# A change to a kernel

A Trainium2 kernel in raw Bass for eight cores. Each change is traced through the code before it is run; then its result is given, and at the end why.

## The inputs

From the reference program:

~~~python
kernel_name = 'mk_adaln_d1_jaxref_r4_1bcd97'
_drawn_inputs = setup_inputs
def setup_inputs(seed: int=0):
    np.random.seed(seed)
    _w = jnp.asarray
    def _L0_attn_setup():
        import jax, jax.numpy as jnp
        import numpy as np
        B, T, K, H = (2, 512, 256, 16)
        key = jax.random.key(seed)
        ks = jax.random.split(key, 9)
        sc = 0.02
        return {'x': jax.random.normal(ks[0], (B, T, K), dtype=jnp.float32), 'Wq_w': jax.random.normal(ks[1], (K, K), dtype=jnp.float32) * sc, 'Wq_b': jax.random.normal(ks[2], (K,), dtype=jnp.float32) * sc, 'Wk_w': jax.random.normal(ks[3], (K, K), dtype=jnp.float32) * sc, 'Wk_b': jax.random.normal(ks[4], (K,), dtype=jnp.float32) * sc, 'Wv_w': jax.random.normal(ks[5], (K, K), dtype=jnp.float32) * sc, 'Wv_b': jax.random.normal(ks[6], (K,), dtype=jnp.float32) * sc, 'Wo_w': jax.random.normal(ks[7], (K, K), dtype=jnp.float32) * sc, 'Wo_b': jax.random.normal(ks[8], (K,), dtype=jnp.float32) * sc}
    _L0_attn_in = _L0_attn_setup()
    def _L0_ffn_setup():
        import jax, jax.numpy as jnp
        import numpy as np
        E = 8
        K = 2
        D = 256
        B, N = (4, 1024)
        DC = 128
        key = jax.random.key(seed)
        ks = jax.random.split(key, 6)
        x = jax.random.normal(ks[0], (B, N, D), jnp.float32)
        cond = jax.random.normal(ks[1], (B, N, DC), jnp.float32)
        mask = jnp.ones((B, N), jnp.float32)
        W_shared = jax.random.normal(ks[2], (D, D), jnp.float32) * 0.02
        W_expert = jax.random.normal(ks[3], (D, D), jnp.float32) * 0.02
        W_gate = jax.random.normal(ks[4], (D, E - 1), jnp.float32) * 0.02
        bias = jnp.zeros((D,), jnp.float32)
        return dict(x=x, cond=cond, mask=mask, W_shared=W_shared, W_expert=W_expert, W_gate=W_gate, bias=bias)
    _L0_ffn_in = _L0_ffn_setup()
    _L0_c = _w((lambda *s: np.random.randn(*s).astype(np.float32) * 0.05)(4, 256))
    _L0_wmod = _w((lambda *s: np.random.randn(*s).astype(np.float32) * 0.05)(256, 6 * 256) * 256 ** (-0.5))
    _d = {'L0_attn_x': _L0_attn_in['x'], 'L0_attn_Wq_w': _L0_attn_in['Wq_w'], 'L0_attn_Wq_b': _L0_attn_in['Wq_b'], 'L0_attn_Wk_w': _L0_attn_in['Wk_w'], 'L0_attn_Wk_b': _L0_attn_in['Wk_b'], 'L0_attn_Wv_w': _L0_attn_in['Wv_w'], 'L0_attn_Wv_b': _L0_attn_in['Wv_b'], 'L0_attn_Wo_w': _L0_attn_in['Wo_w'], 'L0_attn_Wo_b': _L0_attn_in['Wo_b'], 'L0_ffn_cond': _L0_ffn_in['cond'], 'L0_ffn_mask': _L0_ffn_in['mask'], 'L0_ffn_W_shared': _L0_ffn_in['W_shared'], 'L0_ffn_W_expert': _L0_ffn_in['W_expert'], 'L0_ffn_W_gate': _L0_ffn_in['W_gate'], 'L0_ffn_bias': _L0_ffn_in['bias'], 'L0_c': _L0_c, 'L0_wmod': _L0_wmod}
    _x0 = _d['L0_attn_x']
    _d['L0_attn_x'] = jax.random.normal(jax.random.fold_in(jax.random.key(seed), 1), (4, 1024, 256), dtype=_x0.dtype)
    del _x0
    return _d
def setup_inputs(seed=0):
    import zlib
    import numpy as np
    out = dict(_drawn_inputs(seed))
    spreads = {'L0_ffn_bias': (0.0, 0.31)}
    factors = {'L0_attn_Wq_w': 8.0,
     'L0_attn_Wq_b': 8.0,
     'L0_attn_Wk_w': 8.0,
     'L0_attn_Wk_b': 8.0,
     'L0_attn_Wv_w': 8.0,
     'L0_attn_Wv_b': 8.0,
     'L0_attn_Wo_w': 8.0,
     'L0_attn_Wo_b': 8.0,
     'L0_ffn_W_gate': 8.0}
    for name, (base, spread) in spreads.items():
        noise = np.random.default_rng([zlib.crc32(name.encode()), seed]).standard_normal(out[name].shape)
        drawn = base * np.exp(spread * noise) if base else spread * noise
        out[name] = jnp.asarray(drawn.astype(out[name].dtype))
    for name, factor in factors.items():
        out[name] = (out[name] * factor).astype(out[name].dtype)
    return out
~~~

## The kernel

This version passes the check below. Parts that the changes do not touch are left out, as marked.

~~~python
from contextlib import ExitStack
import concourse.bass as bass
from concourse import mybir
from concourse.alu_op_type import AluOpType as ALU
ACT = mybir.ActivationFunctionType
AX = mybir.AxisListType
F32 = mybir.dt.float32
BF16 = mybir.dt.bfloat16
P = 128
CORES = 8
B, T, D = 4, 1024, 256
SHARE = CORES // B
OWN = T // SHARE
H, DH = 16, 16
KT = D // P
NJ = T // P
XN = 2
OT = P // SHARE
NI = OWN // P
NC = 2
CJ, CI = NJ // NC, NI // NC
CK, CQ = T // NC, OWN // NC
BANK = 512
HG = 4
NG = H // HG
GROUPS = NC * NG
HT = H // KT
E_GATE = 7
LN_EPS = 1e-5
GATE_FLOOR = 0.25
SCORE_SCALE = 1.0 / D ** 0.5
MASKED = -1.0e38
NPARTS = 3
Q_PARTS = (1, 2, 0, 0, 0, 1)
K_PARTS = (0, 0, 0, 1, 2, 1)
ROWS = DH * len(Q_PARTS)
M_ROW = ROWS
MROWS = NPARTS
QB = 64
K_ROW = M_ROW + MROWS
ALL_ROWS = K_ROW + OWN // QB
TAIL = ALL_ROWS - ROWS
MOD_SA, MOD_CA, MOD_GA, MOD_SB, MOD_CB, MOD_GB = range(6)
def key_blocks():
    tiles = [[] for _ in range(NC)]
    for i in range(NI):
        seen = (i + 1) * 2 * P
        for piece, key0 in enumerate(range(0, seen, BANK)):
            keys = min(BANK, seen - key0)
            heads = BANK // keys
            tiles[i // CI] += [(i, piece, h, heads, key0, keys) for h in range(0, HG, heads)]
    return tiles
MAX_TILES = key_blocks()
PIECES = 1 + max(x[1] for c in MAX_TILES for x in c)
UNITS = [(c, t, j, max(0, OT * j - CQ * c), CQ - max(0, OT * j - CQ * c), j >= CJ * c)
         for c in range(NC) for t in range(NG) for j in range(CJ * (c + 1))]
NU = len(UNITS)
FIRST_UNIT = {g: next(u for u, x in enumerate(UNITS) if NG * x[0] + x[1] == g) for g in range(GROUPS)}
LAST_UNIT = {g: max(u for u, x in enumerate(UNITS) if NG * x[0] + x[1] == g) for g in range(GROUPS)}
NP_BUF = 4
FILL = (17, 5, 1, 3, 8, 1, 1, 12)
M_STEPS = 5
QK_ORDER = (("k", 0), ("q", 0), ("k", 1), ("q", 1))
def group(c, t):
    return NG * c + t
def masked_before(u):
    return sum(x[5] for x in UNITS[:u + 1])
ORDER = """
fill 0, silu, tails, stats 0, norm 0 0, rstd 0 0, store 0 0 0, copy_tails, spread, modc 0, h 0 0, h 0 1, part 0 0 1,
    part 0 0 2, store 0 0 1, store 0 0 2, store 0 1 0, part 0 1 1, store 0 1 1, store 0 1 2, fill 1,
    fill 2, part 0 1 2, part 0 2 1, stats 1, qk 0 0, rstd 0 1, qk 0 1, qk 0 2, part 0 2 2,
    norm 0 1, late, store 0 2 0, qk 0 3, store 0 3 0, store 0 2 1, part 0 3 1, store 0 2 2, gbc, v 0 0,
    v 0 1, modc 1, h 1 0, h 1 1, part 0 3 2, store 0 3 1, score 0 0 0, score 0 1 0, score 0 0 1, qk 1 0, v 1 0,
    store 0 3 2, store 1 0 0, store 1 0 1, qk 1 1, score 0 0 2, score 0 0 3, score 0 1 1,
    score 0 0 4, store 1 0 2, store 1 1 0, score 0 0 5, score 0 1 2, split 0 0 0, store 1 1 1, part 1 0 1, qk 1 3,
    part 1 0 2, part 1 1 1, bvo, qk 1 2, store 1 1 2, m 0 0, split 0 0 1, store 1 3 0, split 0 0 2, part 1 1 2,
    split 0 0 3, split 0 0 4, part 1 2 1, score 0 1 3, score 0 1 4, score 0 1 5, v 1 1, split 0 1 0,
    split 0 1 1,
attend 0, split 0 1 2, split 0 1 3, split 0 1 4, score 0 2 0, score 0 2 1, store 1 2 0, store 1 2 1,
attend 1, store 1 2 2, score 0 2 2, score 0 2 3,
attend 2, score 0 2 4, part 1 2 2,
attend 3, score 0 2 5, split 0 2 0, store 1 3 1, split 0 2 1, weigh 0, m 0 1, weigh 1, score 0 3 0, score 0 3 1,
    split 0 2 2, split 0 2 3, part 1 3 1,
# ... lines 84 to 135 left out
PLAN = [tuple(int(x) if x.isdigit() else x for x in step.split()) for step in ORDER.replace("\n", " ").split(",")]
TAKERS = {"modc": "dve", "bvo": "dve", "gbc": "act", "h": "act", "v": "act", "score": "dve", "m": "act", "turn": "dve",
          "wo": "dve", "gate": "act", "ffn": "dve"}
def taker(tile):
    if tile[0] == "h":
        return "dve" if tile[1:] == (0, 1) else "act"
    if tile[0] in ("on", "h2"):
        return "act" if tile[1] < CI else ("act", "dve")[(tile[1] if tile[0] == "on" else tile[2]) % 2]
    if tile[0] == "qk":
        return "dve" if tile[1] == 0 else "act"
    return TAKERS[tile[0]]
TILES = [x for x in PLAN if x[0] in ("qk", "on", "h2") or x[0] in TAKERS]
TILE_AT = {x: n for n, x in enumerate(TILES)}
LAST_I = NI - CI
def taken_by(tile):
    what, *arg = tile
    if what == "gate":
        return ("gsoft", *arg)
    if what == "wo" and LAST_I <= arg[0]:
        return ("bias", arg[0])
    if what == "ffn":
        return ("base", arg[0]) if arg[1] == 0 else ("finish", arg[0])
    return ("part", *arg, 1) if what == "qk" and arg[0] == 0 else tile
TAKE_AT = {x: PLAN.index(taken_by(x)) for x in TILES}
TAKEN = {x: sum(taker(y) == taker(x) and TAKE_AT[y] <= TAKE_AT[x] for y in TILES) for x in TILES}
NX, NT = 3, 3
def banks():
    first, last = PLAN.index(("attend", 0)), PLAN.index(("weigh", NU - 1))
    bank, before, held, in_scores, turn = {}, {}, {}, {}, {"first": 0, "beside": 0, "last": 0}
    kept = {("wo", LAST_I, KT - 1): NX + NT, ("wo", NI - 1, KT - 1): NX + NT - 1}
    for x in TILES:
        when = "first" if PLAN.index(x) < first else "beside" if PLAN.index(x) < last else "last"
# ... lines 168 to 174 left out
BANK_OF, BANK_BEFORE, IN_SCORES = banks()
def adaln_block(nc, x, xo, c_t, wmod, wq_t, wk_t, wv_t, wo_t, wse_t, wgate, bqkv_t, rows, drop_key, out):
    with ExitStack() as ctx:
        def sb(name, shape, dt=F32):
            return ctx.enter_context(nc.sbuf_tensor(name, shape, dt))
        def pb(name, shape, dt=F32):
            return ctx.enter_context(nc.psum_tensor(name, shape, dt))
        def sem(name):
            return ctx.enter_context(nc.semaphore(name))
# ... lines 184 to 199 left out
        silu = sb("silu", [P, KT])
        silu_b = sb("silu_b", [P, KT, P])
        modc = sb("modc", [P, 2, 2, KT])
# ... lines 203 to 208 left out
        drop = sb("drop", [P, 1])
        k_tail = sb("k_tail", [P, T], BF16)
        q_tail = sb("q_tail", [P, OWN], BF16)
# ... lines 212 to 215 left out
        stats = [sb("ln0_st", [P, NJ, 6]), sb("ln1_st", [P, NI, 6])]
        mv = [sb("ln0_mv_", [P, NJ, 2]), sb("ln1_mv_", [P, NI, 2])]
        ve = [sb("ln0_ve", [P, NJ]), sb("ln1_ve", [P, NI])]
        rstd = [sb("ln0_rs", [P, NJ]), sb("ln1_rs", [P, NI])]
# ... lines 220 to 223 left out
        qs = sb("qs", [ALL_ROWS, NC, H, CQ], BF16)
        ks = sb("ks", [ALL_ROWS, H, T], BF16)
# ... lines 226 to 232 left out
        on = sb("on", [P, NI, H, DH])
# ... lines 234 to 240 left out
        score = sb("score", [P, NI, 8])
# ... lines 242 to 253 left out
                                          for n in range(NT + 1)]
        spare = work.pop()
        work.append(ps_o[:, :])
        x_loaded = [sem(f"x_loaded{n}") for n in range(NJ // XN)]
        c_loaded = sem("c_loaded")
        wm_loaded = [sem(f"wm_loaded{n}") for n in range(2)]
        wk_loaded = sem("wk_loaded")
        wq_loaded = sem("wq_loaded")
        wv_loaded = sem("wv_loaded")
        tails_copied = sem("tails_copied")
        bv_spread = sem("bv_spread")
        tail_step = sem("tail_step")
        drop_loaded = sem("drop_loaded")
        late_loaded = sem("late_loaded")
        pool_const = sem("pool_const")
        dve_const = sem("dve_const")
        silu_step = sem("silu_step")
        mod_step = sem("mod_step")
        gate_step = sem("gate_step")
        scaled = sem("scaled")
        tile_mm = sem("tile_mm")
# ... lines 275 to 294 left out
        LATE = 5
        SCALED = 5
        def tile_wait(engine, tile):
            engine.wait_ge(tile_mm, TILE_AT[tile] + 1)
        def taken(engine, tile):
            engine.wait_ge(tile_dve if taker(tile) == "dve" else tile_act, TAKEN[tile])
        def bank_of(tile):
            return work[BANK_OF[tile]]
        block = ctx.enter_context(nc.Block())
        @block.sync
        def _(sp):
            def store(c, n, part):
                which, mt = QK_ORDER[n]
                heads = slice(mt * HT, (mt + 1) * HT)
                sp.wait_ge(part_ready[c][part], n + 1)
                for r, x in enumerate(K_PARTS if which == "k" else Q_PARTS):
                    if x == part:
                        rows_to = slice(r, ROWS, len(Q_PARTS))
                        to = ks[rows_to, heads, c * CK:(c + 1) * CK] if which == "k" else qs[rows_to, c, heads, :]
                        sp.dma_start(to, parts[c][n][:, part, :]).then_inc(stacked[c][n], 16)
            def store_out(i):
                taken(sp, ("ffn", i, 1))
                sp.dma_start(out[i * P:(i + 1) * P, :], res[:, i, :]).then_inc(out_stored, 16)
            def late_loads():
                sp.dma_start(bob_bc[:, :, :].rearrange("p n d -> p (n d)"), rows.to_broadcast([P, 2 * D])
                               ).then_inc(late_loaded, 16)
                sp.dma_start(wo[:, :, :], wo_t.rearrange("(k p) n -> p k n", p=P)).then_inc(late_loaded, 16)
                sp.dma_start(wse[:, :, :, :], wse_t.rearrange("(k p) (e n) -> p k e n", p=P, e=2)
                               ).then_inc(late_loaded, 16)
                sp.dma_start(wg[:, :, :], wgate.rearrange("(k p) n -> p k n", p=P)).then_inc(late_loaded, 16)
                sp.dma_start(x1[:, :, :], xo.rearrange("(i p) d -> p i d", p=P)).then_inc(late_loaded, 16)
            def load_x(j):
                sp.dma_start(xs[:, j:j + XN, :], x[j * P:(j + XN) * P, :].rearrange("(j p) d -> p j d", p=P)
                             ).then_inc(x_loaded[j // XN], 16)
# ... lines 329 to 336 left out
            for n in range(CJ, NJ, XN):
                load_x(n)
            sp.dma_start(drop[M_ROW:ALL_ROWS, :], drop_key).then_inc(drop_loaded, 16)
            sp.dma_start(wv[:, :, :], wv_t.rearrange("(k p) n -> p k n", p=P)).then_inc(wv_loaded, 16)
            for m, n in ((MOD_GA, 1), (MOD_SB, 3)):
# ... lines 342 to 351 left out
        def _(pool):
            def consts():
                pool.memset(nhalf[:, :], -0.5).then_inc(pool_const, 1)
                pool.memset(ident[:, :], 0.0).then_inc(pool_const, 1)
                pool.memset(ident_b[:, :], 0.0).then_inc(pool_const, 1)
                pool.memset(mask_b[:, :], 0.0).then_inc(pool_const, 1)
                pool.wait_ge(pool_const, 4)
                for m in (ident, ident_b):
                    pool.affine_select(out=m[:, :], in_=m[:, :], compare_op=ALU.not_equal, fill=1.0, base=0,
                                       pattern=[[-1, P]], channel_multiplier=1).then_inc(pool_const, 1)
                pool.affine_select(out=mask_b[:, :], in_=mask_b[:, :], compare_op=ALU.is_ge, fill=MASKED, base=1,
                                   pattern=[[-1, 2 * P]], channel_multiplier=2).then_inc(pool_const, 1)
                pool.memset(v[:, :, :, DH:DH + 1], 1.0).then_inc(pool_const, 1)
            def rstd_of(s, c):
                n = 1 if s else CJ
                rows_of = slice(n * c, n * c + n)
                pool.wait_ge(ln_mv[s][c], n)
                pool.tensor_scalar(ve[s][:, rows_of], mv[s][:, rows_of, 1], LN_EPS, None, ALU.add
                                   ).then_inc(ln_rstd[s][c], 1)
                pool.wait_ge(ln_rstd[s][c], 1)
                for i in range(n * c, n * c + n, XN):
                    some = slice(i, i + min(n, XN))
                    pool.tensor_tensor(rstd[s][:, some], ve[s][:, some], nhalf[:, 0:min(n, XN)],
                                       ALU.pow).then_inc(ln_rstd[s][c], 1)
            def rest_of(n):
                taken(pool, ("qk", 1, n))
                pool.wait_ge(part_ready[1][0], n + 1)
                pool.wait_ge(part_ready[0][2], n + 1)
                pool.tensor_tensor(rest[n][:, :], stage[n][:, :], parts[1][n][:, 0, :],
                                   ALU.subtract).then_inc(rest_ready, 1)
            def third_part(n):
                pool.wait_ge(part_ready[1][1], n + 1)
                pool.tensor_tensor(parts[1][n][:, 2, :], rest[n][:, :], parts[1][n][:, 1, :],
                                   ALU.subtract).then_inc(part_ready[1][2], 1)
            def gates():
                taken(pool, ("gbc",))
                pool.tensor_scalar(gsign[:, :, :], gate_bc[:, :, :], 0.0, 2.0, ALU.is_ge, ALU.mult).then_inc(gate_step, 1)
                pool.wait_ge(gate_step, 1)
                pool.tensor_scalar(gsign[:, :, :], gsign[:, :, :], 1.0, None, ALU.subtract).then_inc(gate_step, 1)
                pool.wait_ge(gate_step, 2)
                pool.tensor_tensor(gabs[:, :, :], gate_bc[:, :, :], gsign[:, :, :], ALU.mult).then_inc(gate_step, 1)
                pool.wait_ge(gate_step, 3)
                pool.tensor_scalar(gabs[:, :, :], gabs[:, :, :], GATE_FLOOR, None, ALU.max).then_inc(gate_step, 1)
                pool.wait_ge(gate_step, 4)
                pool.tensor_tensor(gate_bc[:, :, :], gsign[:, :, :], gabs[:, :, :], ALU.mult).then_inc(gate_step, 1)
            def scale(n):
# ... lines 398 to 404 left out
                elif n == 1:
                    for k in range(KT):
                        pool.tensor_tensor(wse_g[:, k, :, :], wse[:, k, :, :],
                                           gate_bc[:, 1:2, :].to_broadcast([P, 2, D]), ALU.mult).then_inc(scaled, 1)
                else:
                    pool.wait_ge(scaled, 1)
# ... lines 411 to 413 left out
                                           ALU.add).then_inc(wo_biased, 1)
            def add_bias(i):
                pool.wait_ge(xn_ready[1][i], 1)
                pool.tensor_tensor(x1[:, i, :], x1[:, i, :], gbias[:, 1, :], ALU.add).then_inc(ffn_biased, 1)
            def mask_unit(u):
                pool.wait_ge(exp_done, u + 1)
                pr = probs[u % NP_BUF][:, :, 0:OT]
                pool.affine_select(out=pr, in_=pr, compare_op=ALU.is_ge, fill=0.0, base=1,
                                   pattern=[[0, HG], [2, OT]], channel_multiplier=-1).then_inc(mask_done, 1)
            def tails():
                keys = SHARE * QB
                pool.wait_ge(dve_const, 5)
                pool.affine_select(out=q_tail[:, :], in_=q_tail[:, :], compare_op=ALU.is_ge, fill=0.0,
                                   base=QB - QB * K_ROW - 1, pattern=[[-1, OWN]], channel_multiplier=QB).then_inc(tail_step, 1)
                pool.affine_select(out=k_tail[:, :], in_=k_tail[:, :], compare_op=ALU.is_ge, fill=0.0,
                                   base=keys * K_ROW - keys, pattern=[[1, T]], channel_multiplier=-keys).then_inc(tail_step, 1)
                pool.wait_ge(tail_step, 2)
                pool.affine_select(out=k_tail[:, :], in_=k_tail[:, :], compare_op=ALU.is_ge, fill=0.0,
                                   base=2 * keys - 1 - keys * K_ROW, pattern=[[-1, T]], channel_multiplier=keys
                                   ).then_inc(tail_step, 1)
            def copy_tails():
                pool.wait_ge(tail_step, 3)
                pool.affine_select(out=k_tail[:, :], in_=k_tail[:, :], compare_op=ALU.is_ge, fill=1.0, base=-K_ROW,
                                   pattern=[[0, T]], channel_multiplier=1).then_inc(tail_step, 1)
                pool.wait_ge(drop_loaded, 16)
                pool.wait_ge(tail_step, 4)
                pool.tensor_copy(k_tail[M_ROW:ALL_ROWS, 1:2], drop[M_ROW:ALL_ROWS, :]).then_inc(tail_step, 1)
                pool.wait_ge(tail_step, 5)
                pool.dma_start(ks[M_ROW:ALL_ROWS, :, :], k_tail[M_ROW:ALL_ROWS, :].rearrange("p (o n) -> p o n", o=1)
                               .to_broadcast([TAIL, H, T])).then_inc(tails_copied, 16)
                for c in range(NC):
                    pool.dma_start(qs[M_ROW:ALL_ROWS, c, :, :],
                                   q_tail[M_ROW:ALL_ROWS, c * CQ:(c + 1) * CQ].rearrange("p (o n) -> p o n", o=1)
                                   .to_broadcast([TAIL, H, CQ])).then_inc(tails_copied, 16)
            consts()
            for what, *arg in PLAN:
                if what == "tails":
                    tails()
                elif what == "copy_tails":
                    copy_tails()
                elif what == "rstd":
                    rstd_of(*arg)
                elif what == "part" and arg[0] == 1:
                    (rest_of if arg[2] == 1 else third_part)(arg[1])
                elif what == "gbc":
                    gates()
                elif what == "scale":
                    scale(*arg)
                elif what == "norm" and arg[0] == 1 and arg[1] < LAST_I:
# ... lines 463 to 471 left out
        def _(act):
            def modulate(c, k):
                if (c, k) == (0, 0):
                    act.wait_ge(mod_step, 1)
                    taken(act, ("modc", 0))
                tile_wait(act, ("h", c, k))
                act.activation(ht[:, k, c * CK:(c + 1) * CK], bank_of(("h", c, k)), ACT.Identity,
                               bias=modc[:, 0, 0, k:k + 1], scale=modc[:, 0, 1, k:k + 1]).then_inc(tile_act, 1)
            def modulate2(i, k):
                if i == 0:
                    act.wait_ge(mod_step, 2)
                    taken(act, ("modc", 1))
                tile_wait(act, ("h2", i, k))
                act.activation(ht2[:, k, i * P:(i + 1) * P], bank_of(("h2", i, k))[:, 0:P], ACT.Identity,
                               bias=modc[:, 1, 0, k:k + 1], scale=modc[:, 1, 1, k:k + 1]).then_inc(tile_act, 1)
            def first_part(c, n):
                which, mt = QK_ORDER[n]
                bias = bqk[:, 0 if which == "q" else 1, mt:mt + 1]
                tile_wait(act, ("qk", c, n))
                wide = CK if which == "k" else CQ
                bank = bank_of(("qk", c, n))[:, 0:wide]
                act.activation(parts[c][n][:, 0, :], bank, ACT.Identity, bias=bias).then_inc(part_ready[c][0], 1)
                if c == 1:
                    act.activation(stage[n][:, :], bank, ACT.Identity, bias=bias).then_inc(tile_act, 1)
            def second_part(n):
                act.wait_ge(rest_ready, n + 1)
                act.activation(parts[1][n][:, 1, :], rest[n][:, :], ACT.Copy).then_inc(part_ready[1][1], 1)
            def values(c, n):
                tile_wait(act, ("v", c, n))
                if (c, n) == (0, 0):
                    act.wait_ge(pool_const, 8)
                j = CJ * c + 2 * n
                act.activation(v[:, j:j + 2, :, 0:DH], bank_of(("v", c, n)).rearrange("p (j h d) -> p j h d", j=2, d=DH),
                               ACT.Copy).then_inc(tile_act, 1)
            def exps(u):
                c, t, j, first, width, masked = UNITS[u]
                if u >= NP_BUF:
                    act.wait_ge(pv_done, u - NP_BUF + 1)
                act.wait_ge(st_mm, u + 1)
                act.activation(probs[u % NP_BUF][:, :, 0:width], ps_t[u % 2][:, :, 0:width], ACT.Exp,
                               scale=SCORE_SCALE).then_inc(exp_done, 1)
            def maxima_rows(c, t):
                tile_wait(act, ("m", c, t))
                act.activation(qs[M_ROW:M_ROW + MROWS, c, HG * t:HG * (t + 1), :].rearrange("p h n -> p (h n)"),
                               bank_of(("m", c, t)).bitcast(BF16)[M_ROW:M_ROW + MROWS, :], ACT.Copy).then_inc(tile_act, 1)
            def group_out(g):
                act.wait_ge(pv_done, LAST_UNIT[g] + 1)
                if g >= 2:
                    tile_wait(act, ("turn", (g - 2) // NG, (g - 2) % NG))
                act.activation(ot[:, g % 2, :], ps_o[:, 0:CQ], ACT.Copy).then_inc(po_evac, 1)
            act.wait_ge(c_loaded, 16)
            act.activation(ect[:, :], ct[:, :], ACT.Exp, scale=-1.0).then_inc(silu_step, 1)
            for what, *arg in PLAN:
                if what == "h" and taker((what, *arg)) == "act":
                    modulate(*arg)
                elif what == "h2" and taker((what, *arg)) == "act":
                    modulate2(*arg)
                elif what == "qk":
                    first_part(*arg)
                elif what == "part" and arg[0] == 1 and arg[2] == 1:
                    second_part(arg[1])
                elif what == "v":
                    values(*arg)
                elif what == "gbc":
                    tile_wait(act, ("gbc",))
                    act.activation(gate_bc[:, :, :].rearrange("p e d -> p (e d)"), bank_of(("gbc",)),
                                   ACT.Copy).then_inc(tile_act, 1)
                elif what == "m":
                    maxima_rows(*arg)
# ... lines 541 to 546 left out
                elif what == "on" and taker((what, *arg)) == "act":
                    i, k = arg
                    tile_wait(act, ("on", i, k))
                    act.activation(ont[:, i, k, :], bank_of(("on", i, k))[:, 0:P], ACT.Copy).then_inc(tile_act, 1)
                elif what == "gsoft":
                    i, = arg
# ... lines 553 to 556 left out
        def _(dve):
            def statistics(s, src, i, c):
                dve.bn_stats(stats[s][:, i, :], src).then_inc(ln_stats[s][c], 1)
            def rows_of(i):
                return x1[:, i, :] if i < LAST_I else bank_of(("wo", i, KT - 1))[:, 0:D]
            def add_bias(i):
                dve.wait_ge(xn_ready[1][i], 1)
                dve.tensor_tensor(x1[:, i, :], rows_of(i), gbias[:, 1, :], ALU.add).then_inc(tile_dve, 1)
            def aggregate(s, c):
                n = 1 if s else CJ
                dve.wait_ge(ln_stats[s][c], n)
                for i in range(n * c, n * c + n):
                    dve.bn_aggr(mv[s][:, i, :], stats[s][:, i, :]).then_inc(ln_mv[s][c], 1)
            def normalise(s, c):
                n = 1 if s else CJ
                for i in range(n * c, n * c + n):
                    dve.wait_ge(ln_rstd[s][c], 2 + (i - n * c) // XN)
                    dve.tensor_scalar((xn2 if s else xn)[:, i, :], rows_of(i) if s else xs[:, i, :], mv[s][:, i, 0:1],
                                      rstd[s][:, i:i + 1], ALU.subtract, ALU.mult).then_inc(xn_ready[s][c], 1)
            def first_norm(c):
                for i in range(CJ * c, CJ * c + CJ):
                    dve.wait_ge(x_loaded[i // XN], 16)
                    statistics(0, xs[:, i, :], i, c)
                aggregate(0, c)
            def modulation(half):
                tile_wait(dve, ("modc", half))
                bank = bank_of(("modc", half))
                dve.tensor_copy(modc[:, half, 0, :], bank[:, 0:KT]).then_inc(mod_step, 1)
                dve.tensor_scalar(modc[:, half, 1, :], bank[:, KT:2 * KT], 1.0, None, ALU.add).then_inc(tile_dve, 1)
            def modulate2(i, k):
                tile_wait(dve, ("h2", i, k))
                taken(dve, ("modc", 1))
                dve.wait_ge(mod_step, 2)
                dve.tensor_scalar(ht2[:, k, i * P:(i + 1) * P], bank_of(("h2", i, k))[:, 0:P], modc[:, 1, 1, k:k + 1],
                                  modc[:, 1, 0, k:k + 1], ALU.mult, ALU.add).then_inc(tile_dve, 1)
            def modulate(c, k):
                tile_wait(dve, ("h", c, k))
                taken(dve, ("modc", 0))
                dve.wait_ge(mod_step, 1)
                dve.tensor_scalar(ht[:, k, c * CK:(c + 1) * CK], bank_of(("h", c, k)), modc[:, 0, 1, k:k + 1],
                                  modc[:, 0, 0, k:k + 1], ALU.mult, ALU.add).then_inc(tile_dve, 1)
            def parts_of(n, part):
                which, mt = QK_ORDER[n]
                to = parts[0][n]
# ... lines 601 to 604 left out
                    dve.scalar_tensor_tensor(out=rest[n][:, :], in0=bank_of(("qk", 0, n))[:, 0:wide], scalar=bias,
                                             in1=to[:, 0, :], op0=ALU.add, op1=ALU.subtract).then_inc(tile_dve, 1)
# ... lines 607 to 612 left out
            def maximum(c, t, k):
                i, piece, h0, heads, key0, keys = MAX_TILES[c][k]
                tile_wait(dve, ("score", c, t, k))
                dve.tensor_reduce(mpart[:, t % 2, h0:h0 + heads, i - CI * c, piece],
                                  bank_of(("score", c, t, k))[:, 0:heads * keys].rearrange("p (h n) -> p h n", h=heads),
                                  AX.X, ALU.max).then_inc(tile_dve, 1)
# ... lines 619 to 638 left out
            def turn(c, t):
                tile_wait(dve, ("turn", c, t))
                bank = bank_of(("turn", c, t))[:, 0:CI * P].rearrange("p (i h r) -> p i h r", i=CI, h=HG)
                g = group(c, t)
                dve.reciprocal(rec[:, g, :, :], bank[:, :, :, DH]).then_inc(rec_ready, 1)
                dve.wait_ge(rec_ready, g + 1)
                dve.tensor_tensor(on[:, CI * c:CI * c + CI, HG * t:HG * t + HG, :], bank[:, :, :, 0:DH],
                                  rec[:, g, :, :].rearrange("p i (h o) -> p i h o", o=1).to_broadcast([P, CI, HG, DH]),
                                  ALU.mult).then_inc(tile_dve, 1)
            def output(i, k):
                tile_wait(dve, ("wo", i, k))
                if k == 0:
                    dve.wait_ge(wo_biased, NC)
                else:
                    taken(dve, ("wo", i, k - 1))
                dve.tensor_tensor(x1[:, i, :], bank_of(("wo", i, k))[:, 0:D], x1[:, i, :], ALU.add).then_inc(tile_dve, 1)
            def gate_top(*blocks):
# ... lines 656 to 675 left out
                for i in blocks:
                    dve.wait_ge(g_step[i], 7)
                    dve.tensor_tensor(wsum[:, i:i + 1], wtop[:, i, 0:1], wtop[:, i, 1:2], ALU.add).then_inc(g_step[i], 1)
            def base(i):
                if i < LAST_I:
                    dve.wait_ge(ffn_biased, i + 1)
                else:
                    taken(dve, ("wo", i, KT - 1))
                tile_wait(dve, ("ffn", i, 0))
                dve.tensor_tensor(y[:, i, :], bank_of(("ffn", i, 0))[:, 0:D], x1[:, i, :], ALU.add).then_inc(tile_dve, 1)
            def finish(i):
                taken(dve, ("ffn", i, 0))
                tile_wait(dve, ("ffn", i, 1))
                dve.wait_ge(g_step[i], 8)
                dve.scalar_tensor_tensor(out=res[:, i, :], in0=bank_of(("ffn", i, 1))[:, 0:D], scalar=wsum[:, i:i + 1],
                                         in1=y[:, i, :], op0=ALU.mult, op1=ALU.add).then_inc(tile_dve, 1)
            def consts():
                dve.memset(mpart[:, :, :, :, :], MASKED).then_inc(dve_const, 1)
                dve.memset(score[:, :, E_GATE:], -1.0).then_inc(dve_const, 1)
                dve.memset(ps_o[:, 0:CQ], 0.0).then_inc(dve_const, 1)
                dve.memset(q_tail[:, :], 1.0).then_inc(dve_const, 1)
                dve.memset(k_tail[:, :], MASKED).then_inc(dve_const, 1)
            def silu_of_c():
                dve.wait_ge(silu_step, 1)
                dve.tensor_scalar(ect[:, :], ect[:, :], 1.0, None, ALU.add).then_inc(silu_step, 1)
                dve.wait_ge(silu_step, 2)
                dve.reciprocal(ect[:, :], ect[:, :]).then_inc(silu_step, 1)
                dve.wait_ge(silu_step, 3)
                dve.tensor_tensor(silu[:, :], ct[:, :], ect[:, :], ALU.mult).then_inc(silu_step, 1)
            consts()
            for what, *arg in PLAN:
                if what == "silu":
                    silu_of_c()
                elif what == "stats":
                    first_norm(*arg)
                elif what == "stats2":
                    i, = arg
                    if i < LAST_I:
                        taken(dve, ("wo", i, KT - 1))
                    else:
                        tile_wait(dve, ("wo", i, KT - 1))
                    statistics(1, rows_of(i), i, i)
                elif what == "aggr2":
# ... lines 719 to 725 left out
                elif what == "spread":
                    dve.wait_ge(silu_step, 4)
                    dve.tensor_copy(silu_b[:, :, :], silu[:, :].rearrange("p (k o) -> p k o", o=1)
                                    .to_broadcast([P, KT, P])).then_inc(silu_step, 1)
                    dve.wait_ge(wk_loaded, 32)
                    dve.tensor_copy(bv_b[:, :, :], bqkv[:, 2, :].rearrange("p (k o) -> p k o", o=1)
                                    .to_broadcast([P, KT, P])).then_inc(bv_spread, 1)
                elif what == "bvo":
                    tile_wait(dve, ("bvo",))
# ... lines 735 to 755 left out
                    tile_wait(dve, ("on", i, k))
                    dve.tensor_copy(ont[:, i, k, :], bank_of(("on", i, k))[:, 0:P]).then_inc(tile_dve, 1)
# ... lines 758 to 766 left out
        def _(pe):
            def claim(tile):
                if BANK_BEFORE[tile]:
                    taken(pe, BANK_BEFORE[tile])
                return bank_of(tile)
# ... lines 772 to 784 left out
            def spread_gates():
                bank = claim(("gbc",))
                pe.wait_ge(silu_step, 5)
                pe.wait_ge(wm_loaded[1], 32)
                for e, m in enumerate((MOD_GA, MOD_GB)):
                    for k in range(KT):
                        mm = pe.matmul(bank[:, e * D:(e + 1) * D], silu_b[:, k, :], wm[:, k, m, :],
                                       start=(k == 0), stop=(k == KT - 1))
                mm.then_inc(tile_mm, 1)
            def value_bias():
                bank = claim(("bvo",))
                pe.wait_ge(late_loaded, 16 * LATE)
                pe.wait_ge(bv_spread, 1)
                for k in range(KT):
                    mm = pe.matmul(bank[:, 0:D], bv_b[:, k, :], wo[:, k, :], start=(k == 0), stop=(k == KT - 1))
                mm.then_inc(tile_mm, 1)
            def transpose_h(c, k):
                bank = claim(("h", c, k))
                for q in range(CJ):
                    pe.wait_ge(xn_ready[0][c], q + 1)
                    mm = pe.transpose(bank[:, q * P:(q + 1) * P], xn[:, CJ * c + q, k * P:(k + 1) * P], ident[:, :])
                mm.then_inc(tile_mm, 1)
# ... lines 807 to 820 left out
            def values(c, n):
                bank = claim(("v", c, n))
                taken(pe, ("h", c, KT - 1))
                pe.wait_ge(wv_loaded, 16)
                for i in range(2):
                    j = CJ * c + 2 * n + i
                    for k in range(KT):
                        mm = pe.matmul(bank[:, i * D:(i + 1) * D], ht[:, k, j * P:(j + 1) * P], wv[:, k, :],
                                       start=(k == 0), stop=(k == KT - 1))
                mm.then_inc(tile_mm, 1)
            def scores(c, t, k):
                i, piece, h0, heads, key0, keys = MAX_TILES[c][k]
                if k == 0:
                    tile = t * HG // HT
                    for n in (2 * tile, 2 * tile + 1):
                        pe.wait_ge(stacked[c][n], 16 * len(Q_PARTS))
                    if (c, t) == (0, 0):
                        pe.wait_ge(tails_copied, 16 * (1 + NC))
                bank = claim(("score", c, t, k))
                q0 = (i - CI * c) * P
                diagonal = key0 + keys == (i + 1) * 2 * P
                for h in range(heads):
                    mm = pe.matmul(bank[:, h * keys:(h + 1) * keys], qs[:, c, HG * t + h0 + h, q0:q0 + P],
                                   ks[:, HG * t + h0 + h, key0:key0 + keys],
                                   start=(h == 0), stop=(h == heads - 1 and not diagonal))
                if diagonal:
                    to = bank[:, 0:heads * keys].rearrange("p (h n) -> p h n", h=heads)[:, :, keys - 2 * P:keys]
# ... lines 848 to 850 left out
            def transpose_maxima(c, t):
                bank = claim(("m", c, t)).bitcast(BF16)
                pe.wait_ge(m_step[t % 2], M_STEPS * (group(c, t) // 2 + 1))
                for n in range(HG * CI):
                    mm = pe.transpose(bank[M_ROW:M_ROW + MROWS, n * P:(n + 1) * P], m3[:, t % 2, n, :], ident_b[:, :])
                mm.then_inc(tile_mm, 1)
# ... lines 857 to 884 left out
            def turn(c, t):
                bank = claim(("turn", c, t))
                g = group(c, t)
                pe.wait_ge(po_evac, g + 1)
                for i in range(CI):
                    mm = pe.transpose(bank[:, i * P:(i + 1) * P], ot[:, g % 2, i * P:(i + 1) * P], ident[:, :])
                mm.then_inc(tile_mm, 1)
            def features(i, k):
                bank = claim(("on", i, k))
                taken(pe, ("turn", i // CI, (k + 1) * NG // KT - 1))
                pe.transpose(bank[:, 0:P], on[:, i, k * HT:(k + 1) * HT, :].rearrange("p h d -> p (h d)"),
                             ident[:, :]).then_inc(tile_mm, 1)
            def project_out(i, k):
                last = i >= LAST_I
                bank = bank_of(("wo", i, k)) if last else claim(("wo", i, k))
                taken(pe, ("on", i, k))
                pe.wait_ge(scaled, SCALED)
                pe.matmul(bank[:, 0:D], ont[:, i, k, :], wo_g[:, k, :], start=not last, stop=True).then_inc(tile_mm, 1)
            def gather_rows(i):
                bank = claim(("wo", i, KT - 1))
                if i == LAST_I:
                    pe.wait_ge(po_evac, GROUPS)
                pe.wait_ge(wo_biased, NC)
                pe.wait_ge(scaled, SCALED)
                pe.matmul(bank[:, 0:D], ident[:, :], x1[:, i, :], start=True, stop=False)
                for k in range(KT - 1):
                    taken(pe, ("on", i, k))
                    pe.matmul(bank[:, 0:D], ont[:, i, k, :], wo_g[:, k, :], start=False, stop=False)
            def transpose_h2(i, k):
                bank = claim(("h2", i, k))
                pe.wait_ge(xn_ready[1][i], 1)
                pe.transpose(bank[:, 0:P], xn2[:, i, k * P:(k + 1) * P], ident[:, :]).then_inc(tile_mm, 1)
            def gate_logits(i):
                bank = claim(("gate", i))
                for k in range(KT):
                    taken(pe, ("h2", i, k))
                for k in range(KT):
                    mm = pe.matmul(bank[:, 0:E_GATE], ht2[:, k, i * P:(i + 1) * P], wg[:, k, :],
                                   start=(k == 0), stop=(k == KT - 1))
                mm.then_inc(tile_mm, 1)
            def ffn(i, e):
                bank = claim(("ffn", i, e))
                if e == 0:
                    for k in range(KT):
                        taken(pe, ("h2", i, k))
                    pe.wait_ge(scaled, SCALED)
                for k in range(KT):
                    mm = pe.matmul(bank[:, 0:D], ht2[:, k, i * P:(i + 1) * P], wse_g[:, k, e, :],
                                   start=(k == 0), stop=(k == KT - 1))
                mm.then_inc(tile_mm, 1)
            def fill(n):
                for _ in range(FILL[n]):
                    pe.matmul(spare[:, 0:2 * P], ident_b[:, :], mask_b[:, :], start=True, stop=True)
# ... lines 938 to 975 left out
def kernel(L0_attn_x, L0_attn_Wq_w, L0_attn_Wq_b, L0_attn_Wk_w, L0_attn_Wk_b, L0_attn_Wv_w, L0_attn_Wv_b,
# ... lines 977 to 981 left out
    def rows(a):
        return np.ascontiguousarray(a)
    def turned(a):
        return np.ascontiguousarray(np.asarray(a).T)
    def columns(a):
        return turned(np.asarray(a).reshape(KT, P))
    def heads_inside(a):
        a = np.asarray(a)
        return a.reshape(KT, HT, DH, -1).transpose(0, 2, 1, 3).reshape(a.shape)
# ... lines 991 to 1000 left out
    for core in range(CORES):
# ... lines 1002 to 1006 left out
        drop_key = np.array([[1.0]] * MROWS + [[0.0]] * (TAIL - MROWS - 1) + [[0.0 if parity else MASKED]], np.float32)
        in_maps.append(dict(shared, x=pairs, xo=rows(own), c_t=columns(c_all[b]), drop_key=drop_key))
    nc = bacc.Bacc("TRN2", target_bir_lowering=False, num_devices=1)
    args = {n: nc.dram_tensor(n, a.shape, mybir.dt.from_np(a.dtype), kind="ExternalInput").ap()
            for n, a in in_maps[0].items()}
    args["out"] = nc.dram_tensor("out", (OWN, D), F32, kind="ExternalOutput").ap()
    adaln_block(nc, **args)
    r = run_bass_kernel_spmd(nc, in_maps, core_ids=list(range(CORES)))
    both = [np.stack([r.results[SHARE * b + parity]["out"] for parity in range(SHARE)], 1) for b in range(B)]
    return np.stack([x.reshape(T, D) for x in both])
~~~

## The check

Each version is built for the chip and then run in the instruction-level simulator with its race detector on. The run must end, and the outputs must be finite and agree with the reference within bounds. A version can fail by a data race, a semaphore race, a deadlock, NaN or inf, wrong values, a read of memory that it has not written, or a refusal by the build. The simulator fills memory that was never written with NaN and refuses most reads of bytes that still belong to an earlier tile.

## Change 1, to the kernel above

~~~diff
--- before.py
+++ after.py
@@ -66,12 +66,12 @@
 def masked_before(u):
     return sum(x[5] for x in UNITS[:u + 1])
 ORDER = """
-fill 0, silu, tails, stats 0, norm 0 0, rstd 0 0, store 0 0 0, copy_tails, spread, modc 0, h 0 0, h 0 1, part 0 0 1,
-    part 0 0 2, store 0 0 1, store 0 0 2, store 0 1 0, part 0 1 1, store 0 1 1, store 0 1 2, fill 1,
+fill 0, silu, band, ones, k_tails 0 8, k_tails 8 4, stats 0, k_tails 12 4, norm 0 0, rstd 0 0, store 0 0 0,
+    q_tails 0, q_tails 1, modc 0, h 0 0, h 0 1, drop_key, spread, part 0 0 1, part 0 0 2, store 0 0 1, store 0 0 2, store 0 1 0, part 0 1 1, store 0 1 1, store 0 1 2, fill 1,
     fill 2, part 0 1 2, part 0 2 1, stats 1, qk 0 0, rstd 0 1, qk 0 1, qk 0 2, part 0 2 2,
-    norm 0 1, late, store 0 2 0, qk 0 3, store 0 3 0, store 0 2 1, part 0 3 1, store 0 2 2, gbc, v 0 0,
+    norm 0 1, store 0 2 0, qk 0 3, store 0 3 0, store 0 2 1, part 0 3 1, store 0 2 2, gbc, v 0 0,
     v 0 1, modc 1, h 1 0, h 1 1, part 0 3 2, store 0 3 1, score 0 0 0, score 0 1 0, score 0 0 1, qk 1 0, v 1 0,
-    store 0 3 2, store 1 0 0, store 1 0 1, qk 1 1, score 0 0 2, score 0 0 3, score 0 1 1,
+    store 0 3 2, late, store 1 0 0, store 1 0 1, qk 1 1, score 0 0 2, score 0 0 3, score 0 1 1,
     score 0 0 4, store 1 0 2, store 1 1 0, score 0 0 5, score 0 1 2, split 0 0 0, store 1 1 1, part 1 0 1, qk 1 3,
     part 1 0 2, part 1 1 1, bvo, qk 1 2, store 1 1 2, m 0 0, split 0 0 1, store 1 3 0, split 0 0 2, part 1 1 2,
     split 0 0 3, split 0 0 4, part 1 2 1, score 0 1 3, score 0 1 4, score 0 1 5, v 1 1, split 0 1 0,
@@ -260,9 +260,16 @@
         wk_loaded = sem("wk_loaded")
         wq_loaded = sem("wq_loaded")
         wv_loaded = sem("wv_loaded")
-        tails_copied = sem("tails_copied")
+        k_cleared = sem("k_cleared")
+        q_cleared = sem("q_cleared")
+        k_banded = sem("k_banded")
+        q_banded = sem("q_banded")
+        k_ones = sem("k_ones")
+        k_tailed_act = sem("k_tailed_act")
+        k_tailed_dve = sem("k_tailed_dve")
+        q_tailed = [sem(f"q_tailed{c}") for c in range(NC)]
+        slot_dropped = sem("slot_dropped")
         bv_spread = sem("bv_spread")
-        tail_step = sem("tail_step")
         drop_loaded = sem("drop_loaded")
         late_loaded = sem("late_loaded")
         pool_const = sem("pool_const")
@@ -420,37 +427,20 @@
                 pr = probs[u % NP_BUF][:, :, 0:OT]
                 pool.affine_select(out=pr, in_=pr, compare_op=ALU.is_ge, fill=0.0, base=1,
                                    pattern=[[0, HG], [2, OT]], channel_multiplier=-1).then_inc(mask_done, 1)
-            def tails():
-                keys = SHARE * QB
-                pool.wait_ge(dve_const, 5)
+            def band():
+                pool.wait_ge(k_cleared, 1)
+                rows_of = k_tail[:, :].rearrange("p (b n) -> p b n", n=SHARE * QB)
+                pool.affine_select(out=rows_of, in_=rows_of, compare_op=ALU.not_equal, fill=MASKED,
+                                   base=K_ROW - 1, pattern=[[1, T // (SHARE * QB)], [0, SHARE * QB]],
+                                   channel_multiplier=-1).then_inc(k_banded, 1)
+                pool.wait_ge(q_cleared, 1)
                 pool.affine_select(out=q_tail[:, :], in_=q_tail[:, :], compare_op=ALU.is_ge, fill=0.0,
-                                   base=QB - QB * K_ROW - 1, pattern=[[-1, OWN]], channel_multiplier=QB).then_inc(tail_step, 1)
-                pool.affine_select(out=k_tail[:, :], in_=k_tail[:, :], compare_op=ALU.is_ge, fill=0.0,
-                                   base=keys * K_ROW - keys, pattern=[[1, T]], channel_multiplier=-keys).then_inc(tail_step, 1)
-                pool.wait_ge(tail_step, 2)
-                pool.affine_select(out=k_tail[:, :], in_=k_tail[:, :], compare_op=ALU.is_ge, fill=0.0,
-                                   base=2 * keys - 1 - keys * K_ROW, pattern=[[-1, T]], channel_multiplier=keys
-                                   ).then_inc(tail_step, 1)
-            def copy_tails():
-                pool.wait_ge(tail_step, 3)
-                pool.affine_select(out=k_tail[:, :], in_=k_tail[:, :], compare_op=ALU.is_ge, fill=1.0, base=-K_ROW,
-                                   pattern=[[0, T]], channel_multiplier=1).then_inc(tail_step, 1)
-                pool.wait_ge(drop_loaded, 16)
-                pool.wait_ge(tail_step, 4)
-                pool.tensor_copy(k_tail[M_ROW:ALL_ROWS, 1:2], drop[M_ROW:ALL_ROWS, :]).then_inc(tail_step, 1)
-                pool.wait_ge(tail_step, 5)
-                pool.dma_start(ks[M_ROW:ALL_ROWS, :, :], k_tail[M_ROW:ALL_ROWS, :].rearrange("p (o n) -> p o n", o=1)
-                               .to_broadcast([TAIL, H, T])).then_inc(tails_copied, 16)
-                for c in range(NC):
-                    pool.dma_start(qs[M_ROW:ALL_ROWS, c, :, :],
-                                   q_tail[M_ROW:ALL_ROWS, c * CQ:(c + 1) * CQ].rearrange("p (o n) -> p o n", o=1)
-                                   .to_broadcast([TAIL, H, CQ])).then_inc(tails_copied, 16)
+                                   base=QB - QB * K_ROW - 1, pattern=[[-1, OWN]], channel_multiplier=QB
+                                   ).then_inc(q_banded, 1)
             consts()
             for what, *arg in PLAN:
-                if what == "tails":
-                    tails()
-                elif what == "copy_tails":
-                    copy_tails()
+                if what == "band":
+                    band()
                 elif what == "rstd":
                     rstd_of(*arg)
                 elif what == "part" and arg[0] == 1:
@@ -519,10 +509,24 @@
                 if g >= 2:
                     tile_wait(act, ("turn", (g - 2) // NG, (g - 2) % NG))
                 act.activation(ot[:, g % 2, :], ps_o[:, 0:CQ], ACT.Copy).then_inc(po_evac, 1)
+            def k_tails(first, heads):
+                act.wait_ge(k_ones, 1)
+                act.activation(ks[M_ROW:ALL_ROWS, first:first + heads, :],
+                               k_tail[M_ROW:ALL_ROWS, :].rearrange("p (o n) -> p o n", o=1)
+                               .to_broadcast([TAIL, heads, T]), ACT.Copy).then_inc(k_tailed_act, 1)
+            def q_tails(c):
+                act.wait_ge(q_banded, 1)
+                act.activation(qs[M_ROW:ALL_ROWS, c, :, :],
+                               q_tail[M_ROW:ALL_ROWS, c * CQ:(c + 1) * CQ].rearrange("p (o n) -> p o n", o=1)
+                               .to_broadcast([TAIL, H, CQ]), ACT.Copy).then_inc(q_tailed[c], 1)
             act.wait_ge(c_loaded, 16)
             act.activation(ect[:, :], ct[:, :], ACT.Exp, scale=-1.0).then_inc(silu_step, 1)
             for what, *arg in PLAN:
-                if what == "h" and taker((what, *arg)) == "act":
+                if what == "k_tails" and arg[0] == 0:
+                    k_tails(*arg)
+                elif what == "q_tails" and arg[0] == 1:
+                    q_tails(*arg)
+                elif what == "h" and taker((what, *arg)) == "act":
                     modulate(*arg)
                 elif what == "h2" and taker((what, *arg)) == "act":
                     modulate2(*arg)
@@ -690,11 +694,30 @@
                 dve.scalar_tensor_tensor(out=res[:, i, :], in0=bank_of(("ffn", i, 1))[:, 0:D], scalar=wsum[:, i:i + 1],
                                          in1=y[:, i, :], op0=ALU.mult, op1=ALU.add).then_inc(tile_dve, 1)
             def consts():
+                dve.memset(k_tail[:, :], 0.0).then_inc(k_cleared, 1)
+                dve.memset(q_tail[:, :], 1.0).then_inc(q_cleared, 1)
                 dve.memset(mpart[:, :, :, :, :], MASKED).then_inc(dve_const, 1)
                 dve.memset(score[:, :, E_GATE:], -1.0).then_inc(dve_const, 1)
                 dve.memset(ps_o[:, 0:CQ], 0.0).then_inc(dve_const, 1)
-                dve.memset(q_tail[:, :], 1.0).then_inc(dve_const, 1)
-                dve.memset(k_tail[:, :], MASKED).then_inc(dve_const, 1)
+            def drop_slot():
+                dve.wait_ge(drop_loaded, 16)
+                dve.wait_ge(k_tailed_act, 1)
+                dve.wait_ge(k_tailed_dve, 2)
+                dve.tensor_copy(ks[M_ROW:ALL_ROWS, :, 1:2], drop[M_ROW:ALL_ROWS, :].rearrange("p (h o) -> p h o", o=1)
+                                 .to_broadcast([TAIL, H, 1])).then_inc(slot_dropped, 1)
+            def ones():
+                dve.wait_ge(k_banded, 1)
+                dve.memset(k_tail[M_ROW:M_ROW + MROWS, :], 1.0).then_inc(k_ones, 1)
+            def k_tails(first, heads):
+                dve.wait_ge(k_ones, 1)
+                dve.tensor_copy(ks[M_ROW:ALL_ROWS, first:first + heads, :],
+                                k_tail[M_ROW:ALL_ROWS, :].rearrange("p (o n) -> p o n", o=1)
+                                .to_broadcast([TAIL, heads, T])).then_inc(k_tailed_dve, 1)
+            def q_tails(c):
+                dve.wait_ge(q_banded, 1)
+                dve.tensor_copy(qs[M_ROW:ALL_ROWS, c, :, :],
+                                q_tail[M_ROW:ALL_ROWS, c * CQ:(c + 1) * CQ].rearrange("p (o n) -> p o n", o=1)
+                                .to_broadcast([TAIL, H, CQ])).then_inc(q_tailed[c], 1)
             def silu_of_c():
                 dve.wait_ge(silu_step, 1)
                 dve.tensor_scalar(ect[:, :], ect[:, :], 1.0, None, ALU.add).then_inc(silu_step, 1)
@@ -706,6 +729,14 @@
             for what, *arg in PLAN:
                 if what == "silu":
                     silu_of_c()
+                elif what == "ones":
+                    ones()
+                elif what == "drop_key":
+                    drop_slot()
+                elif what == "k_tails" and arg[0] > 0:
+                    k_tails(*arg)
+                elif what == "q_tails" and arg[0] == 0:
+                    q_tails(*arg)
                 elif what == "stats":
                     first_norm(*arg)
                 elif what == "stats2":
@@ -834,8 +865,9 @@
                     tile = t * HG // HT
                     for n in (2 * tile, 2 * tile + 1):
                         pe.wait_ge(stacked[c][n], 16 * len(Q_PARTS))
-                    if (c, t) == (0, 0):
-                        pe.wait_ge(tails_copied, 16 * (1 + NC))
+                    if t == 0:
+                        pe.wait_ge(q_tailed[c], 1)
+                        pe.wait_ge(slot_dropped, 1)
                 bank = claim(("score", c, t, k))
                 q0 = (i - CI * c) * P
                 diagonal = key0 + keys == (i + 1) * 2 * P
~~~

### Trace

1. The diff in order.
- ORDER: `tails`, `copy_tails` go; `band`, `ones`, `k_tails` (three), `q_tails` (two), `drop_key` come; `spread` moves behind `h 0 1`; `late` moves behind `store 0 3 2`.
- Semaphores: `tails_copied`, `tail_step` go; ten come (`q_tailed` is two).
- Pool: `tails`, `copy_tails` replaced by `band` on k_tail and q_tail.
- Act: `k_tails(0, 8)` writes ks rows 96:107; `q_tails(1)` writes qs.
- DVE: memset order and semaphores; `drop_slot`, `ones`, `k_tails`, `q_tails(0)`.
- PE: `scores` waits `q_tailed[c]` and `slot_dropped` at t == 0.

2. Constants. ROWS = 16*6 = 96, M_ROW = 96, K_ROW = 99, ALL_ROWS = 99 + 8 = 107, TAIL = 11, SHARE*QB = 128, T/128 = 8. CK = 512, CQ = 256.

3. Is the k tail the same table? The old selects kept MASKED where n >= 128(p-98) and n <= 128(p-97)-1, so block b = p-98 in row p, and then filled rows below 99 with 1.0. The new one clears to 0.0 and fills MASKED where `K_ROW - 1 + b - p` is zero, so b = p-98 again. Row 99 masks columns 128..255, row 102 masks block 4, and row 106 would mask block 8, which does not exist. Row 98 gets MASKED in block 0, but `dve.memset(k_tail[M_ROW:M_ROW + MROWS, :], 1.0)` rewrites rows 96..98. The tables are equal on rows 96..106.

4. Is the q tail the same? The select has the same base, pattern and multiplier over a memset of 1.0: row 99 keeps n <= 63, row 106 keeps n <= 511, and rows 96..98 are zero. It is unchanged.

5. Column 1. Formerly drop was copied into `k_tail[..., 1:2]` before the broadcast; now it goes straight to `ks[M_ROW:ALL_ROWS, :, 1:2]` for 16 heads. drop is [P, 1], so the slice views as [11,1,1], broadcast to [11,16,1]. drop_key holds 3 ones, 11-3-1 = 7 zeros and one last value, 11 rows. The same bytes result, provided it lands after all bulk copies.

6. Does it? `drop_slot` waits `k_tailed_act` 1 and `k_tailed_dve` 2. PLAN gives `k_tails 0 8` (Act, arg 0) and `8 4`, `12 4` (DVE, arg > 0): one and two increments, heads 0..7, 8..11, 12..15. All 16 heads are covered, and each count is exactly its total. `wait_ge(drop_loaded, 16)` orders the DMA of drop. No write of the column remains unordered.

7. The k_tail chain. DVE memset increments `k_cleared`; Pool waits it and increments `k_banded`; DVE `ones` waits that and increments `k_ones`; both copiers wait `k_ones`. Nobody writes k_tail afterwards. Act never waits `k_banded` itself, but the increment of `k_ones` belongs to an instruction issued after DVE's wait on it. For q_tail: `q_cleared`, `q_banded`, then both copiers wait `q_banded`. Each semaphore has one incrementing engine, so no wait can be met by a different increment.

8. Do the tail copies meet the store DMAs or the maxima rows? The stores use `slice(r, ROWS, len(Q_PARTS))`, rows 0..95 only. `maxima_rows(0, t)` on Act writes qs rows 96..98, which DVE wrote in `q_tails(0)`. Act waits tile m(0, t), whose PE increment lies behind PE's `wait_ge(q_tailed[0], 1)` at score 0 0 0. For c = 1 Act's own q_tails(1) is followed by m(1, t), behind PE's wait on `q_tailed[1]`. The write-after-write is ordered in both chunks.

9. PE reads. Score 0 0 0 is the first score in PLAN, before score 0 1 0, and waits `slot_dropped`; that sits behind all ks tails. `q_tailed[0]` covers qs chunk 0. The score 1 0 0 line falls among left-out ORDER lines. Even if another t came first in chunk 1, Act's in-order q_tails(1) precedes its h 0 0 evacuation, which PE takes before values.

10. Operand legality. Act and DVE outputs begin at partition 96 with 11 partitions, inside the last quadrant, and inputs begin there too. All are SBUF bf16, with fp32 drop as an input. Patterns are [11,8,1024], [11,4,1024], [11,16,256]; the zero step is on the source only. The partition comes from dim 0 in each view, as the Trainium skill's SBUF page requires. Pool's select uses two pattern entries over a [P,8,128] view. The values 0, 1 and MASKED pass through fp32 unchanged from their bf16 form.

11. Can the new waits close a cycle? Act: exp first, then k_tails waiting `k_ones`. DVE: consts, silu (waits that exp), ones (waits Pool band, which needs only the first two DVE memsets and Pool consts). Then a copy, stats 0, the second copy, and norm 0 0 waiting Pool rstd, which follows band. Act's q_tails(1) needs only band. drop_key needs drop, loaded by SP before its PLAN steps in the printed part. No cycle appears.

12. spread behind modc 0. `modulation` on DVE waits PE's modc tile; would PE need silu_b? PE's modulation body is left out. The DVE side copies `bank[:, 0:KT]`, one column per k, which a single-column operand silu would give (ready at step 4); silu_b is used in the printed `spread_gates` with `silu_step` 5, later. Nothing printed makes modc wait on spread. bv_b is read only at bvo, behind `bv_spread`. The `wk_loaded` 32 wait on DVE still precedes `part 0 0 1`.

13. late later. SP now issues it after store 0 3 2, which waits part_ready[0][2] >= 4. Steps between the two positions are gbc (wm), v (wv), modc 1, h 1, part 0 3 2, scores 0 0 0 to 0 0 1, qk 1 0, v 1 0; none of the printed bodies waits `late_loaded`. bvo does, and comes afterwards. There is no circular wait.

14. dve_const now totals 3, where it was 5. The printed wait on 5 was in `tails` and is removed. mpart, score and ps_o keep counts 1, 2, 3, so a left-out wait up to 3 means the same; a left-out wait above 3 would hang, and none is printed. The removed Pool wait also carried the memsets' completion to others. The mpart memset is now followed by DVE's own later instructions, whose completion DVE awaits (`silu_step` 2), on a queue the Trainium skill's PSUM page calls strict FIFO. `maximum` comes long after.

15. PLAN-derived counts: the relative order of modc 0, h 0 0, h 0 1 and qk tiles in TILES is unchanged and the new names are in no TAKERS entry, so TILE_AT, TAKEN and banks keep their values. Eight more semaphores net leave 256 far off by the printed list.

16. Forecast: the riskiest new access is the drop_slot write of ks column 1 over copies from two engines, and it is closed by `dve.wait_ge(k_tailed_act, 1)` with `dve.wait_ge(k_tailed_dve, 2)`. The remaining doubts are left-out waits on `dve_const` and `silu_step`. The version should pass.

Verdict before the run: it passes the check (chance of passing: 85 in 100).

### Result

The version passed the check.

## Why change 1 passed

A near version failed with a data race:

~~~text
RaceCondition: Serialization hazard (Pool instruction with Q7 core 6 reading SBUF partitions 96-111 then Pool instruction with Q7 core 0 reading SBUF partitions 96-111): the earlier instruction is Pool instruction #12 and engine Pool is only synchronized with Pool instructions through #8 when the current instruction issues; two Q7 cores both reading, or both writing, the same 16 SBUF partitions at the same time can corrupt data and hang the Pool engine (seen on trn2 hardware). Make the Pool engine wait for the earlier instruction's completion before it issues the current one.
Earlier instruction:
[cut]
~~~

From that version to this one (the hunks that bear on the fault; one other is left out):

~~~diff
--- before.py
+++ after.py
@@ -430,25 +430,16 @@
             def band():
                 pool.wait_ge(k_cleared, 1)
-                rows_of = k_tail[M_ROW:ALL_ROWS, :].rearrange("p (b n) -> p b n", n=SHARE * QB)
+                rows_of = k_tail[:, :].rearrange("p (b n) -> p b n", n=SHARE * QB)
                 pool.affine_select(out=rows_of, in_=rows_of, compare_op=ALU.not_equal, fill=MASKED,
-                                   base=K_ROW - M_ROW - 1, pattern=[[1, T // (SHARE * QB)], [0, SHARE * QB]],
+                                   base=K_ROW - 1, pattern=[[1, T // (SHARE * QB)], [0, SHARE * QB]],
                                    channel_multiplier=-1).then_inc(k_banded, 1)
                 pool.wait_ge(q_cleared, 1)
-                rows_of = q_tail[M_ROW:ALL_ROWS, :]
-                pool.affine_select(out=rows_of, in_=rows_of, compare_op=ALU.is_ge, fill=0.0,
-                                   base=QB - QB * (K_ROW - M_ROW) - 1, pattern=[[-1, OWN]], channel_multiplier=QB
+                pool.affine_select(out=q_tail[:, :], in_=q_tail[:, :], compare_op=ALU.is_ge, fill=0.0,
+                                   base=QB - QB * K_ROW - 1, pattern=[[-1, OWN]], channel_multiplier=QB
                                    ).then_inc(q_banded, 1)
-            def drop_slot():
-                pool.wait_ge(drop_loaded, 16)
-                pool.wait_ge(k_tailed_act, 1)
-                pool.wait_ge(k_tailed_dve, 2)
-                pool.tensor_copy(ks[M_ROW:ALL_ROWS, :, 1:2], drop[M_ROW:ALL_ROWS, :].rearrange("p (h o) -> p h o", o=1)
-                                 .to_broadcast([TAIL, H, 1])).then_inc(slot_dropped, 1)
             consts()
             for what, *arg in PLAN:
                 if what == "band":
                     band()
-                elif what == "drop_key":
-                    drop_slot()
                 elif what == "rstd":
                     rstd_of(*arg)
@@ -709,4 +700,10 @@
                 dve.memset(score[:, :, E_GATE:], -1.0).then_inc(dve_const, 1)
                 dve.memset(ps_o[:, 0:CQ], 0.0).then_inc(dve_const, 1)
+            def drop_slot():
+                dve.wait_ge(drop_loaded, 16)
+                dve.wait_ge(k_tailed_act, 1)
+                dve.wait_ge(k_tailed_dve, 2)
+                dve.tensor_copy(ks[M_ROW:ALL_ROWS, :, 1:2], drop[M_ROW:ALL_ROWS, :].rearrange("p (h o) -> p h o", o=1)
+                                 .to_broadcast([TAIL, H, 1])).then_inc(slot_dropped, 1)
             def ones():
                 dve.wait_ge(k_banded, 1)
@@ -735,4 +732,6 @@
                 elif what == "ones":
                     ones()
+                elif what == "drop_key":
+                    drop_slot()
                 elif what == "k_tails" and arg[0] > 0:
                     k_tails(*arg)
~~~

The easiest place to break is Pool's `band()`. Its first select follows the selects of `consts()` with `pool.wait_ge(k_cleared, 1)` as the only wait between them, and that counts a DVE memset, so no earlier Pool select is awaited.

`rows_of = k_tail[:, :]` keeps this right. Like `ident`, `ident_b` and `mask_b`, the operand starts at partition 0, so core 6 has partitions 96-111 in both instructions and takes them in its own order.

The near version used `k_tail[M_ROW:ALL_ROWS, :]`. Counted from the start partition, core 0 then reads partitions 96-111 while core 6 may still be in a full-range select. The message names exactly those cores and partitions, with Pool synchronized only through #8, which fits `pool.wait_ge(pool_const, 4)`. The pair is likely the last `consts()` select (`mask_b`) and the first `band()` select. The deciding rule comes from the message and the settled core map.

The bases follow the view: `K_ROW - M_ROW - 1` = 2 became `K_ROW - 1` = 98, so the same cells are masked.

`drop_slot` also started at 96, and likely raced on Pool with the last `ALU.pow` of `rstd_of(0, 0)`, which no Pool wait covers (not run alone). It now runs on DVE, whose waits for `k_tailed_act` 1 and `k_tailed_dve` 2 keep it after every bulk copy into `ks`.

On a chip. No chip run of this version is shown, and a pass in the simulator leaves that open.

The trace in hindsight. The forecast was right. Steps 5 and 6 decided the values and order of column 1, and steps 3 and 7 the k table and its chain. No step asked which Q7 core serves partitions 96-111, the risk the near version met; step 10 looked only at the Pool select's pattern.

Step 13 is false: "Steps between the two positions are gbc (wm), v (wv), modc 1, h 1, part 0 3 2". Eight more lie there: `store 0 2 0`, `qk 0 3`, `store 0 3 0`, `store 0 2 1`, `part 0 3 1`, `store 0 2 2`, `store 0 3 1`, `store 0 3 2`.

Step 12 rested on the left-out body of `modulation` on PE, step 9 on left-out ORDER lines, step 14 on unseen `dve_const` waits. The pass settles all three for the simulator: no hang and no early read.

To carry over. When a change adds or re-slices Pool compute instructions, compare the start partition with that of each unawaited earlier Pool instruction: different starts can put two Q7 cores on the same 16 partitions, so check for a wait on the earlier one's completion.
